# A change to a kernel

A Trainium2 kernel in raw Bass. Each change is traced through the code before it is run; then its result is given, and at the end why.

## The inputs

The reference program's inputs, by name, type and shape:

~~~text
x: float32 [1250, 1024]
src: int32 [40000]
dst: int32 [40000]
L0_gnn_W1: float32 [1024, 1024]
L0_gnn_b1: float32 [1024]
L0_gnn_gamma: float32 [1024]
L0_gnn_beta: float32 [1024]
L0_gnn_W2: float32 [1024, 1024]
L0_gnn_b2: float32 [1024]
L0_mix_Wq: float32 [1024, 1024]
L0_mix_Wk: float32 [1024, 1024]
L0_mix_Wv: float32 [1024, 1024]
L0_mix_proj: float32 [64, 256]
L0_mix_Wo: float32 [1024, 1024]
L0_mix_bo: float32 [1024]
L0_ffn_Wr: float32 [8, 1024]
L0_ffn_W1: float32 [8, 512, 1024]
L0_ffn_W2: float32 [8, 1024, 256]
~~~

## The kernel

This version passes the check below. Parts that the changes do not touch are left out, as marked.

~~~python
from contextlib import ExitStack
import numpy as np
import concourse.bass as bass
from concourse import mybir
F32 = mybir.dt.float32
F32R = mybir.dt.float32r
# ... lines 7 to 12 stand in the diff
N, D = 1250, 1024
T = 125
NT = N // T
KD = D // 128
CW = 418
NP = 3 * CW
# ... lines 19 to 22 left out
NG = NCH // GC
HEADS, DH, FEAT = 16, 64, 256
PAIRS = HEADS // 2
EXP, FF = 8, 256
BN_EPS, LN_EPS, ATT_EPS = 1e-5, 1e-5, 1e-8
COMBOS = ((0, 0), (0, 1), (1, 0))
def slab_steps():
    s = [("H", 1, f) for f in range(KD)] + [("H", 2, f) for f in range(KD)]
    s += [("V", 0), ("K", 0), ("Q", 0)]
# ... lines 32 to 39 stand in the diff
def steps():
    o = [("LNA",)]
    for b in range(NT):
        o.append(("G", b))
# ... lines 44 to 51 left out
    def with_split(key):
        n = SLAB[key] + 1
        return ([("P", n)] if n < len(SLABS) else []) + [key]
# ... lines 55 to 70 left out
    for p in range(PAIRS):
        more = p + 1 < PAIRS
# ... lines 73 to 82 left out
    for f in range(KD):
        o += with_split(("O", f))
        if f:
            o.append(("OT", f - 1))
    o += [("OT", KD - 1), ("LN2",), ("FL", 0)]
    for j in range(NT):
# ... lines 89 to 120 stand in the diff
        small = lambda name, shape, dt=F32: ctx.enter_context(nc.sbuf_tensor(name, shape, dt))
        ident = small("ident", [128, 128])
        onesf = small("onesf", [128, 128])
        zeros = small("zeros", [128, 128], BF16)
# ... lines 125 to 138 left out
        nw = small("nw", [128, 6 * NT])
# ... lines 140 to 143 left out
        rstd = small("rstd", [T, NT])
        bst = small("bst", [128, 3 * 6])
        bmv = small("bmv", [128, 2])
        bsc = small("bsc", [128, 2])
# ... lines 148 to 153 stand in the diff
        BIG = 2 * KD * NP * 4
        big = [at("big_hi", 0, [128, KD, NP], F32R), at("big_lo", BIG // 2, [128, KD, NP], F32R)]
        slab_raw = [at(f"slab_raw{s}", BIG + 4096 * s, [128, KD * 128]) for s in range(2)]
        slab_p = [[at(f"slab_{'hl'[q]}{s}", BIG + 8192 + 8192 * s + 4096 * q, [128, KD, 128], F32R)
                   for q in range(2)] for s in range(2)]
        R = BIG + 24576
# ... lines 160 to 201 left out
        acc = at("acc", R, [T, NT, D])
        gnn_in = [at(f"gnn_in{s}", R + 40960 + 5024 * s, [128, NP]) for s in range(2)]
        otmp = [at(f"otmp{s}", R + 51008 + 5024 * s, [128, NP]) for s in range(2)]
# ... lines 205 to 234 stand in the diff
        oh_ready = [sem(f"oh_ready{j}") for j in range(GC)]
        oh_used = [sem(f"oh_used{j}") for j in range(GC)]
        diag_added = sem("diag_added")
# ... lines 238 to 263 left out
        gnn_landed = [sem(f"gnn_landed{s}") for s in range(2)]
        xr_landed = [sem(f"xr_landed{s}") for s in range(2)]
        ln2_var = sem("ln2_var")
# ... lines 267 to 275 stand in the diff
        dve_done = sem("dve_done")
        wr_zeroed = sem("wr_zeroed")
        wr_hi = sem("wr_hi")
# ... lines 279 to 281 left out
        def chunks(ap):
            return ap.rearrange("p (q c) -> p q c", c=CW)
        def cols(ps, rows_=128):
            return ps[:rows_, :].rearrange("p (q c) -> p q c", c=512)[:, :, :CW]
        def blocks(ps, n, w, rows_):
            return ps[:rows_, :n * 128].rearrange("p (j c) -> p j c", c=128)[:, :, :w]
# ... lines 288 to 293 left out
        def _(sp):
            sp.dma_start(dsti[:, :], dst_cols).then_inc(edges_in, 16)
            sp.dma_start(srci[:, :], src_cols).then_inc(edges_in, 16)
            sp.dma_start(grp_i[:, :], dst_groups).then_inc(edges_in, 16)
# ... lines 298 to 314 left out
            for k in ORDER:
# ... lines 316 to 320 left out
                elif k[0] == "LNB":
                    i = k[1]
                    sp.wait_ge(act_done, ACTED[k])
# ... lines 324 to 328 left out
                    sp.dma_start(xs_d[0].rearrange("f p (j c) -> j p f c", c=128)[i],
                                 x0t[i % 2][:, :].rearrange("p (f c) -> p f c", c=128)
                                 ).then_inc(x0_stored[i % 2], 16)
# ... lines 332 to 337 stand in the diff
                        load_xs(2, 0)
                        load_xs(2, 1)
                    if t + 2 < KD:
                        sp.wait_ge(dve_done, DVED[k])
                        load_xs(layer, t + 2)
                elif k[0] == "P":
                    n = k[1]
                    if n + 2 < len(SLABS):
                        sp.wait_ge(dve_done, DVED[k])
                        sp.dma_start(slab_raw[n % 2][:, :], slabs[n + 2]).then_inc(slab_landed[n % 2], 16)
                elif k[0] == "HT":
                    sp.wait_ge(act_done, ACTED[k])
                    sp.dma_start(xs_d[1][k[1]], hout[:, :]).then_inc(h_stored, 16)
                elif k[0] == "H" and k[1] == 2:
                    f = k[2]
                    sp.wait_ge(act_done, ACTED[k])
# ... lines 354 to 382 left out
                elif k[0] == "AP":
                    if k[1] + 2 < KD:
                        sp.wait_ge(dve_done, DVED[k])
                        sp.dma_start(at_in[k[1] % 2][:, :], at_d[k[1] + 2]).then_inc(at_landed[k[1] % 2], 16)
                elif k[0] == "O":
                    f = k[1]
                    if f + 2 < KD:
                        sp.wait_ge(dve_done, DVED[k])
                        sp.dma_start(gnn_in[f % 2][:, :], gnn_d[f + 2]).then_inc(gnn_landed[f % 2], 16)
                elif k[0] == "OT":
                    f = k[1]
                    if f + 2 < KD:
                        sp.wait_ge(dve_done, DVED[k])
                        sp.dma_start(x_in[f % 2][:, :, :],
                                     x.rearrange("(j p) (f c) -> f p j c", p=T, c=128)[f + 2]
# ... lines 398 to 416 stand in the diff
            pool.memset(onesf[:, :], 1.0).then_inc(memset_done, 1)
            pool.memset(eps[:, :], LN_EPS).then_inc(memset_done, 1)
            pool.memset(adj[:, :, N:NP].bitcast(F32), 0.0).then_inc(memset_done, 1)
            pool.memset(dinv_b[:, N:NP], 0.0).then_inc(memset_done, 1)
# ... lines 421 to 425 left out
            for k in ORDER:
                if k[0] == "G":
# ... lines 428 to 430 left out
                    pool.wait_ge(act_done, ACTED[k])
                    blk = cnt[b % 2][:, T * b:T * b + T]
                    pool.tensor_tensor(blk, blk, ident[:T, :T], ALU.add).then_inc(diag_added, 1)
                elif k[0] == "MP":
                    pool.wait_ge(dve_done, DVED[("XT", 0)])
# ... lines 436 to 440 left out
                elif k[0] == "LNB":
                    i = k[1]
                    pool.wait_ge(act_done, ACTED[k])
                    pool.wait_ge(pe_landed[i % 2], 16 * (i // 2 + 1))
                    if i >= 2:
# ... lines 446 to 451 stand in the diff
            def link(ins):
                links[0] += 1
                ins.then_inc(achain, 1)
                act.wait_ge(achain, links[0])
            def done(k, ins, free=True):
                ins.then_inc(act_done, 1)
            copy = lambda o, i, **kw: act.activation(o, i, ACT.Copy, **kw)
            for k in ORDER:
# ... lines 460 to 462 left out
                if kind in PSUM_KINDS:
                    u, s = FULL[k], slot_of(k)
                    ps = slot[s]
                    if kind not in ("Z", "VA"):
                        act.wait_ge(psum_full, u)
                if kind == "LNA":
                    for i in range(NT):
# ... lines 470 to 473 left out
                        ins = act.activation(xt[i % 2][:, :], dx[:, i, :], ACT.Square, accum_out=vsum[:, i:i + 1])
# ... lines 475 to 567 left out
                elif kind == "QP":
                    act.activation(chunks(qp_p[0][:, k[3], :]), cols(ps), ACT.Relu).then_inc(act_done, 1)
                elif kind == "AT":
# ... lines 571 to 574 left out
                    if p and h == 0:
                        act.wait_ge(dve_done, DVED[("RC", p - 1)])
                    o, a, b = 64 * h, 64 * h, 64 - 64 * h
                    copy(chunks(num[o:o + 64, :]), cols(ps)[a:a + 64])
                    ins = copy(chunks(nrm[o:o + 64, :]), cols(ps)[b:b + 64], bias=ATT_EPS)
                    ins.then_inc(act_done, 1)
                elif kind == "AP":
                    t = k[1]
                    act.wait_ge(at_landed[t % 2], 16 * (t // 2 + 1))
                    copy(big[0][:, t, :], at_in[t % 2][:, :]).then_inc(act_done, 1)
# ... lines 585 to 587 left out
                elif kind == "R":
                    copy(chunks(lgt[:, :]), cols(ps, 2 * EXP)).then_inc(act_done, 1)
                elif kind == "RT":
# ... lines 591 to 613 stand in the diff
            def link(ins):
                links[0] += 1
                ins.then_inc(chain, 1)
                dve.wait_ge(chain, links[0])
            def tt(o, a, b, op):
                return dve.tensor_tensor(o, a, b, op)
            def ts(o, a, s1, op0, s2=None, op1=None):
                return dve.tensor_scalar(o, a, s1, s2, op0, op1) if op1 is not None else \
                    dve.tensor_scalar(o, a, s1, None, op0)
# ... lines 623 to 661 left out
            for k in ORDER:
# ... lines 663 to 794 left out
                elif kind == "OT":
                    f = k[1]
                    dve.wait_ge(psum_full, u)
# ... lines 798 to 800 left out
                elif kind == "LN2":
                    dve.wait_ge(dve_done, DVED[("OT", KD - 1)])
# ... lines 803 to 806 left out
                    ts(nw[:T, 0:NT], l2mv[:, 1:2 * NT:2], LN_EPS, ALU.add).then_inc(ln2_var, 1)
                    dve.wait_ge(ln2_std, 1)
                    dve.wait_ge(ln2_var, 1)
                    link(newton(rstd[:, :], nw[:T, 0:NT], std[:T, :], NT, T, nw[:, NT:3 * NT]))
                elif kind == "FL":
# ... lines 812 to 817 stand in the diff
                    dve.wait_ge(act_done, ACTED[k])
                    dve.wait_ge(const_in, 16 * 4)
                    l_, rk, rt = lg[:, :, :], rank[:, :, :], rtmp[:, :, :]
                    two = lg2[:, :].rearrange("p (j e) -> p j e", e=2 * EXP)
# ... lines 822 to 832 left out
                    m1, m2, df, ex, w1, w2_ = (rsm[:, NT * i:NT * i + NT] for i in range(6))
# ... lines 834 to 837 left out
                    tt(df, m2, m1, ALU.subtract).then_inc(exp_in, 1)
                    dve.wait_ge(exp_out, 1)
                    link(ts(w2_, ex, 1.0, ALU.add))
                    link(dve.reciprocal(w1, w2_))
                    link(tt(w2_, ex, w1, ALU.mult))
# ... lines 843 to 874 stand in the diff
                u = FULL[k] - 1
                if u >= 2:
                    before = UNITS[u - 2]
# ... lines 878 to 885 stand in the diff
                        ten.wait_ge(act_done, ACTED[before])
            def slab_product(k, ps):
                n = SLAB[k]
                ten.wait_ge(dve_done, DVED[("P", n)])
                w = slab_p[n % 2]
                for kt in range(KD):
                    if k[0] == "O" and k[1] == 0:
                        ten.wait_ge(dve_done, DVED[("AP", kt)])
                    for c, (a, b) in enumerate(COMBOS):
                        for q in range(3):
                            mm = ten.matmul(ps[:, 512 * q:512 * q + CW], w[a][:, kt, :],
# ... lines 897 to 900 left out
            for k in ORDER:
# ... lines 902 to 907 left out
                if kind == "G":
# ... lines 909 to 924 left out
                    for to, at_, w in span:
                        mm = ten.matmul(ps[:T, to:to + w], zeros[:T, :T], iota_t[:, at_:at_ + w],
                                        start=False, stop=True, skip_group_check=True)
                    start = end
                elif kind == "GT":
                    b = k[1]
                    ten.wait_ge(diag_added, b + 1)
                    for j in range(NT):
                        mm = ten.transpose(ps[:T, 128 * j:128 * j + T], cnt[b % 2][:, T * j:T * j + T],
                                           ident[:T, :T])
                elif kind == "DB":
                    ten.wait_ge(diag_ready, 1)
                    for j in range(NT):
                        mm = ten.matmul(ps[:, 128 * j:128 * j + T], onesf[:T, :], diag[:, j, :],
                                        start=True, stop=True)
                elif kind == "Z":
                    _, layer, t = k
                    ten.wait_ge(dve_done, DVED[("ZP", layer, t)])
                    for j in range(NT):
                        for a in range(2):
                            for q in range(3):
# ... lines 946 to 960 stand in the diff
                        src_t = htmp[k[1] % 2]
                        ten.wait_ge(act_done, ACTED[("H", 1, k[1])])
                    elif kind == "VT":
                        src_t = vt
                        ten.wait_ge(act_done, ACTED[("V", k[1])])
                    else:
                        src_t = otmp[k[1] % 2]
                        ten.wait_ge(dve_done, DVED[("O", k[1])])
                    for j in range(NT):
                        mm = ten.transpose(ps[:T, 128 * j:128 * j + 128], src_t[:, T * j:T * j + T], ident[:, :])
                elif kind in ("XT", "FT"):
# ... lines 972 to 975 left out
                    else:
                        src_t = flat[i % 2]
                        ten.wait_ge(dve_done, DVED[("FL", i)])
                    for j in range(KD):
                        mm = ten.transpose(ps[:, 128 * j:128 * j + T], src_t[:, 128 * j:128 * j + 128],
# ... lines 981 to 1017 left out
                elif kind == "AT":
                    p, h = k[1], k[2]
                    ten.wait_ge(dve_done, DVED[("S", p)])
                    ten.wait_ge(dve_done, DVED[("QP", p, h, 1)])
                    for f in range(2):
                        for c, (a, b) in enumerate(COMBOS):
                            for q in range(3):
                                mm = ten.matmul(ps[:, 512 * q:512 * q + CW], s_p[a][:, h, f, :],
                                                qp_p[b][:, f, CW * q:CW * q + CW],
                                                start=(f == 0 and c == 0), stop=(f == 1 and c == 2))
                elif kind == "R":
                    ten.wait_ge(dve_done, DVED[("FT", NT - 1)])
                    for kt in range(KD):
                        for a in range(2):
                            for q in range(3):
                                mm = ten.matmul(ps[:, 512 * q:512 * q + CW],
                                                wr_p[a][:, 2 * EXP * kt:2 * EXP * kt + 128],
                                                big[a][:, kt, CW * q:CW * q + CW],
                                                start=(kt == 0 and a == 0), stop=(kt == KD - 1 and a == 1))
                elif kind == "RT":
                    ten.wait_ge(act_done, ACTED[("R",)])
# ... lines 1039 to 1058 stand in the diff
    ang = (pos * div).astype(np.float32)
    return np.stack([np.sin(ang), np.cos(ang)], axis=-1).reshape(N, D).astype(np.float32)
def kernel(x, src, dst, L0_gnn_W1, L0_gnn_b1, L0_gnn_gamma, L0_gnn_beta, L0_gnn_W2, L0_gnn_b2,
# ... lines 1062 to 1065 left out
    def columns(w):
        return np.asarray(w).reshape(KD, 128, KD, 128).transpose(2, 1, 0, 3).reshape(KD, 128, D)
    by_name = {("H", 1): columns(L0_gnn_W1), ("H", 2): columns(L0_gnn_W2), "V": columns(L0_mix_Wv),
# ... lines 1069 to 1077 stand in the diff
    arrays = {
        "x": f(x),
        "src_cols": f(src).reshape(NCH, CH).T, "dst_cols": f(dst).reshape(NCH, CH).T,
# ... lines 1081 to 1088 left out
        "group_no": np.concatenate([
            np.stack([np.arange(NG) + 1, NG - np.arange(NG)], axis=1),
            np.tile(np.arange(NT) * T, (NG, 1)), np.tile(np.arange(NT) * T + T, (NG, 1))], axis=1
        ).astype(np.float32),
# ... lines 1093 to 1104 stand in the diff
~~~

## The check

Each version is built for the chip and then run in the instruction-level simulator with its race detector on. The run must end, and the outputs must be finite and agree with the reference within bounds. A version can fail by a data race, a semaphore race, a deadlock, NaN or inf, wrong values, a read of memory that it has not written, or a refusal by the build. The simulator fills memory that was never written with NaN and refuses most reads of bytes that still belong to an earlier tile. The race detector takes semaphore waits and drains, with what follows from them, as order. Queue order serves between TensorE's matmuls and transposes, except in the row-tile case below; on another engine it does not order a compute instruction's write after an earlier compute instruction's read, whatever the distance. It also counts as data races, when nothing orders them, two engines on one PSUM bank and 32-partition quadrant, reads included; two matmuls from different row tiles of one tiling mode into one bank and quadrant; and two Pool instructions in which different Q7 cores both read or both write the same 16 partitions, the cores being counted from each operand's start partition. A wait on an engine's compute instruction covers its earlier compute instructions. Most reads of SBUF or PSUM bytes last written under another tensor's name are refused, padding included.

## Change 1, to the kernel above

~~~diff
--- before.py
+++ after.py
@@ -7,6 +7,7 @@
 BF16 = mybir.dt.bfloat16
 F16 = mybir.dt.float16
 I32 = mybir.dt.int32
+U32 = mybir.dt.uint32
 ALU = mybir.AluOpType
 ACT = mybir.ActivationFunctionType
 AX = mybir.AxisListType
@@ -32,8 +33,6 @@
     for p in range(1, PAIRS):
         s += [("K", p), ("Q", p), ("V", p)]
     s += [("O", f) for f in range(KD)]
-    for e in range(EXP):
-        s += [("GA", e, 0), ("VA", e, 0), ("GA", e, 1), ("VA", e, 1)]
     return s
 SLABS = slab_steps()
 SLAB = {k: n for n, k in enumerate(SLABS)}
@@ -89,32 +88,51 @@
         if j + 1 < NT:
             o.append(("FL", j + 1))
         o.append(("FT", j))
-    o += [("R",), ("RT",), ("W2P", 0)]
-    for e in range(EXP):
-        o += with_split(("GA", e, 0))
-        if e:
-            o += [("OUT", e - 1, j) for j in range(NT)] + [("W2P", e)]
-        for key in (("VA", e, 0), ("GA", e, 1), ("VA", e, 1)):
-            o += with_split(key)
-    o += [("OUT", EXP - 1, j) for j in range(NT)]
+    o += [("R",), ("RT",), ("PX",)]
     return o
 ORDER = steps()
 PSUM_KINDS = {"G", "GT", "DB", "Z", "H", "HT", "XT", "V", "VT", "K", "Q", "KK", "QP", "AT",
-              "O", "OT", "FT", "R", "RT", "S", "GA", "VA", "OUT"}
-ACT_KINDS = PSUM_KINDS - {"O", "OT", "OUT"} | {"P", "ZP", "KC", "AP", "W2P", "LNB", "MP"}
+              "O", "OT", "FT", "R", "RT", "PX", "S"}
+ACT_KINDS = PSUM_KINDS - {"O", "OT", "PX"} | {"P", "ZP", "KC", "AP", "LNB", "MP"}
 DVE_KINDS = {"ZP", "Z", "P", "XT", "VT", "K", "Q", "KK", "S", "QP", "RC", "AP", "O", "OT",
-             "FL", "FT", "RT", "W2P", "MP", "VA", "OUT"}
-def numbered(kinds):
-    return {k: n + 1 for n, k in enumerate(k for k in ORDER if k[0] in kinds)}
+             "FL", "FT", "RT", "PX", "MP"}
+def numbered(kinds, order=ORDER):
+    return {k: n + 1 for n, k in enumerate(k for k in order if k[0] in kinds)}
 FULL = numbered(PSUM_KINDS)
 ACTED = numbered(ACT_KINDS)
 DVED = numbered(DVE_KINDS)
 def slot_of(key):
     return (FULL[key] - 1) % 2
-def freed(key):
-    return (FULL[key] - 1) // 2 + 1
-def build(nc, x, src_cols, dst_cols, dst_groups, slabs, w2, wr, proj, feat_rows, consts, group_no, tie,
-          iota, pe, out):
+RT_ = 105
+NRT = 4
+CAP = NRT * RT_
+ROUNDS = -(-N // CAP)
+HALVES = FF // 128
+WS = 2 * HALVES
+NWS = EXP * WS
+def round_steps():
+    o = [("WP", 0), ("WP", 1), ("LS", 0), ("LS", 1), ("W2P", 0)] + [("XE", 0, i) for i in range(NRT)]
+    for e in range(EXP):
+        for n, key in enumerate((("GA", e, 0), ("VA", e, 0), ("GA", e, 1), ("VA", e, 1))):
+            m = WS * e + n + 2
+            o += [("WP", m)] if m < NWS else []
+            o.append(key)
+            if e + 1 < EXP and n >= 2:
+                o.append(("XE", e + 1, n - 2))
+        if e + 1 < EXP:
+            o += [("XE", e + 1, i) for i in range(2, NRT)] + [("W2P", e + 1)]
+        o += [("LS", e + 2)] if e + 2 < EXP else []
+        o += [("OUT", e, i) for i in range(NRT)]
+    return o
+ROUND = round_steps()
+WIDE = numbered({"XE", "OUT"}, ROUND)
+NARROW = numbered({"GA", "VA"}, ROUND)
+R_FULL = numbered({"XE", "OUT", "GA", "VA", "LS"}, ROUND)
+R_ACT = numbered({"WP", "W2P", "XE", "GA", "VA", "OUT"}, ROUND)
+R_DVE = numbered({"WP", "W2P", "XE", "VA", "LS"}, ROUND)
+WIDE_KEYS, NARROW_KEYS = list(WIDE), list(NARROW)
+def build(nc, x, src_cols, dst_cols, dst_groups, slabs, w1, w2, wr, proj, feat_rows, consts, group_no, tie,
+          iota, pe, blank, before, places, tokens, out):
     ctx = ExitStack()
     with ctx:
         sem = lambda name: ctx.enter_context(nc.semaphore(name))
@@ -148,6 +166,12 @@
         l2st = small("l2st", [T, 2 * 6])
         l2mv = small("l2mv", [T, 2 * NT])
         rw = small("rw", [T, NT * EXP])
+        place_no = small("place_no", [RT_, NRT])
+        token = [small(f"token{s}", [RT_, NRT], U32) for s in range(3)]
+        share = [small(f"share{s}", [RT_, NRT]) for s in range(3)]
+        ls_a = small("ls_a", [RT_, NRT])
+        ls_b = small("ls_b", [RT_, NRT])
+        rounds_n = small("rounds_n", [1, 1], I32)
         base = (nc.sbuf_base + 31) // 32 * 32
         def at(name, off, shape, dt=F32):
             return nc.alloc_sbuf_tensor_at(name, shape, dt, offset=base + off)
@@ -205,30 +229,51 @@
         x_in = [at(f"x_in{s}", R + 61056 + 5120 * s, [T, NT, 128]) for s in range(2)]
         at_in = [at(f"at_in{s}", R + 71296 + 5024 * s, [128, NP]) for s in range(2)]
         flat = [at(f"flat{s}", R + 40960 + 4096 * s, [T, D]) for s in range(2)]
-        a_p = [at(f"a_{'hl'[q]}", R + 40960 + 10048 * q, [128, 2, NP], F32R) for q in range(2)]
-        sil = at("sil", R + 61056, [128, NP])
-        actt = at("actt", R + 66080, [128, NP])
-        w2_raw = at("w2_raw", R + 71104, [128, 2, D])
-        w2_p = [at(f"w2_{'hl'[q]}", R + 79296 + 8192 * q, [128, 2, D], F32R) for q in range(2)]
         lg = at("lg", R + 61056, [T, NT, EXP])
-        lgt = at("lgt", R + 40960, [2 * EXP, NP])
-        lg2 = at("lg2", R + 45984, [T, NT * 2 * EXP])
+        lgt = at("lgt", R + 71680, [2 * EXP, NP])
+        lg2 = at("lg2", R + 76800, [T, NT * 2 * EXP])
         cmp_gt = at("cmp_gt", R + 61376, [T, NT, EXP * EXP])
         cmp_ge = at("cmp_ge", R + 66080, [T, NT, EXP * EXP])
         tie_t = at("tie_t", R + 95680, [T, EXP * EXP])
         rank = at("rank", R + 95936, [T, NT, EXP])
         rsm = at("rsm", R + 96256, [T, 8 * NT])
         rtmp = at("rtmp", R + 96576, [T, NT, EXP])
+        xe_p = [[at(f"xe_{'hl'[q]}{s}", 26880 * s + 13440 * q, [128, KD, CAP], F32R) for q in range(2)]
+                for s in range(2)]
+        ws_p = [[at(f"ws_{'hl'[q]}{s}", 53760 + 8192 * s + 4096 * q, [128, KD, 128], F32R)
+                 for q in range(2)] for s in range(3)]
+        pos = at("pos", 78336, [T, NT * EXP])
+        rec = at("rec", 78656, [T, NT, EXP, 6], BF16)
+        ws_raw = [at(f"ws_raw{s}", BIG + 4096 * s, [128, KD * 128]) for s in range(4)]
+        w2_raw = at("w2_raw", BIG + 16384, [128, 2, D])
+        xg = [at(f"xg{s}", R + 16384 * s, [RT_, NRT, D]) for s in range(2)]
+        y = [at(f"y{i}", R + 32768 + 4096 * i, [RT_, D]) for i in range(NRT)]
+        w2_p = [[at(f"w2_{'hl'[q]}{s}", R + 49152 + 16384 * s + 8192 * q, [128, 2, D], F32R)
+                 for q in range(2)] for s in range(2)]
+        a_p = [at(f"a_{'hl'[q]}", R + 81920 + 3360 * q, [128, 2, CAP], F32R) for q in range(2)]
+        sil = at("sil", R + 88640, [128, CAP])
+        actt = at("actt", R + 90336, [128, CAP])
+        hit = at("hit", R + 92032, [T, NT, CAP], BF16)
+        place_iota = at("place_iota", R + 100448, [T, CAP], F16)
+        before_t = at("before_t", R + 101312, [T, 2 * T], F16)
+        sel = at("sel", R + 101824, [T, NT * EXP], F16)
+        tok_t = at("tok_t", R + 97280, [T, NT, 3])
         slot = [ctx.enter_context(nc.psum_tensor(f"slot{s}", [128, 1536], F32)) for s in range(2)]
         kvb = ctx.enter_context(nc.psum_tensor("kvb", [128, 512], F32))
+        lsb = ctx.enter_context(nc.psum_tensor("lsb", [128, 512], F32))
+        wide = [ps_[:, 0:1024] for ps_ in slot]
+        narrow = [slot[0][:, 1024:1024 + CAP], slot[1][:, 1024:1024 + CAP], kvb[:, :CAP]]
         xn_d = nc.dram_tensor("xn_d", [N, D], F32, kind="Internal").ap()
         xs_d = [nc.dram_tensor(f"xs_d{i}", [KD, T, NT * 128], F32, kind="Internal").ap() for i in range(2)]
         gnn_d = nc.dram_tensor("gnn_d", [KD, 128, NP], F32, kind="Internal").ap()
         at_d = nc.dram_tensor("at_d", [KD, 128, NP], F32, kind="Internal").ap()
+        flat_d = nc.dram_tensor("flat_d", [N + CAP, D], F32, kind="Internal").ap()
         const_in = sem("const_in")
         edges_in = sem("edges_in")
         memset_done = sem("memset_done")
         chain = sem("chain")
+        round_chain = sem("round_chain")
+        sel_ready = sem("sel_ready")
         bounds_ready = sem("bounds_ready")
         keys_ready = sem("keys_ready")
         keys_max = sem("keys_max")
@@ -267,9 +312,22 @@
         ln2_std = sem("ln2_std")
         exp_in = sem("exp_in")
         exp_out = sem("exp_out")
+        blanks_in = sem("blanks_in")
+        lists_in = sem("lists_in")
+        flat_stored = [sem(f"flat_stored{s}") for s in range(2)]
+        x2_stored = sem("x2_stored")
+        rounds_ready = sem("rounds_ready")
+        ws_landed = [sem(f"ws_landed{s}") for s in range(4)]
         w2_landed = sem("w2_landed")
+        hits_ready = sem("hits_ready")
+        gathered = [sem(f"gathered{s}") for s in range(2)]
         act_made = sem("act_made")
-        out_stored = sem("out_stored")
+        sp_passed = sem("sp_passed")
+        pool_passed = sem("pool_passed")
+        added = sem("added")
+        expert_full = sem("expert_full")
+        expert_act = sem("expert_act")
+        expert_dve = sem("expert_dve")
         psum_full = sem("psum_full")
         slot_free = [sem(f"slot_free{s}") for s in range(2)]
         act_done = sem("act_done")
@@ -332,6 +390,8 @@
                 elif k[0] == "DEG":
                     load_xs(1, 0)
                     load_xs(1, 1)
+                    sp.dma_start(flat_d[N:N + CAP, :], blank).then_inc(blanks_in, 16)
+                    sp.dma_start(out[N:N + CAP, :], blank).then_inc(blanks_in, 16)
                 elif k[0] == "ZP":
                     _, layer, t = k
                     if layer == 2 and t == 0:
@@ -398,19 +458,36 @@
                                      ).then_inc(xr_landed[f % 2], 16)
                     if f == KD - 1:
                         sp.wait_ge(dve_done, DVED[k])
-                        sp.dma_start(w2_raw[:, :, :].rearrange("p a c -> p (a c)"), w2[0]).then_inc(w2_landed, 16)
                         sp.dma_start(tie_t[:, :], tie).then_inc(const_in, 16)
-                elif k[0] == "W2P":
-                    e = k[1]
-                    if e + 1 < EXP:
-                        sp.wait_ge(dve_done, DVED[k])
-                        sp.dma_start(w2_raw[:, :, :].rearrange("p a c -> p (a c)"), w2[e + 1]
-                                     ).then_inc(w2_landed, 16)
-                elif k[0] == "OUT" and k[1] == EXP - 1:
-                    j = k[2]
+                        sp.dma_start(place_iota[:, :], iota[:, 0:CAP]).then_inc(lists_in, 16)
+                        sp.dma_start(before_t[:, :], before).then_inc(lists_in, 16)
+                        sp.dma_start(place_no[:, :], places).then_inc(lists_in, 16)
+                        sp.dma_start(tok_t[:, :, :].rearrange("p j c -> p (j c)"), tokens).then_inc(lists_in, 16)
+                        for j in range(NT):
+                            sp.dma_start(out[T * j:T * j + T, :], acc[:, j, :]).then_inc(x2_stored, 16)
+                elif k[0] == "FL":
+                    j = k[1]
                     sp.wait_ge(dve_done, DVED[k])
-                    sp.dma_start(out[T * j:T * j + T, :], acc[:, j, :]).then_inc(out_stored, 16)
-            sp.wait_ge(out_stored, 16 * NT)
+                    sp.dma_start(flat_d[T * j:T * j + T, :], flat[j % 2][:, :]).then_inc(flat_stored[j % 2], 16)
+            sp.wait_ge(rounds_ready, 1)
+            rounds = sp.value_load(rounds_n[0:1, 0:1], min_val=1, max_val=ROUNDS)
+            with sp.Fori(0, rounds) as r:
+                def load_ws(m):
+                    sp.dma_start(ws_raw[m % 4][:, :], w1[m]).then_inc(ws_landed[m % 4], 16)
+                def load_w2(e):
+                    sp.dma_start(w2_raw[:, :, :].rearrange("p a c -> p (a c)"), w2[e]).then_inc(w2_landed, 16)
+                for m in range(4):
+                    load_ws(m)
+                load_w2(0)
+                for k in ROUND:
+                    if k[0] == "WP" and k[1] + 4 < NWS:
+                        sp.wait_ge(expert_dve, r * len(R_DVE) + R_DVE[k])
+                        load_ws(k[1] + 4)
+                    elif k[0] == "W2P" and k[1] + 1 < EXP:
+                        sp.wait_ge(expert_dve, r * len(R_DVE) + R_DVE[k])
+                        load_w2(k[1] + 1)
+                sp.wait_ge(expert_dve, (r + 1) * len(R_DVE))
+                sp.sem_inc(sp_passed, 1)
         @block.gpsimd
         def _(pool):
             pool.memset(zeros[:, :], 0.0).then_inc(memset_done, 1)
@@ -446,6 +523,35 @@
                         pool.wait_ge(x0_stored[i % 2], 16 * (i // 2))
                     pool.tensor_tensor(x0t[i % 2][:, :], xn[i % 2][:, :], pet[i % 2][:, :], ALU.add
                                        ).then_inc(x0_ready, 1)
+            pool.wait_ge(blanks_in, 32)
+            pool.wait_ge(x2_stored, 16 * NT)
+            for s in range(2):
+                pool.wait_ge(flat_stored[s], 16 * NT // 2)
+            pool.wait_ge(rounds_ready, 1)
+            rounds = pool.value_load(rounds_n[0:1, 0:1], min_val=1, max_val=ROUNDS)
+            with pool.Fori(0, rounds) as r:
+                def gather(e):
+                    pool.wait_ge(expert_dve, r * len(R_DVE) + R_DVE[("LS", e)])
+                    if e >= 2:
+                        pool.wait_ge(expert_full, r * len(R_FULL) + R_FULL[("XE", e - 2, NRT - 1)])
+                    pool.sem_inc(pool_passed, 1)
+                    for i in range(NRT):
+                        pool.indirect_dma_start(xg[e % 2][:, i, :], None, flat_d,
+                                                bass.IndirectOffsetOnAxis(ap=token[e % 3][:, i:i + 1], axis=0)
+                                                ).then_inc(gathered[e % 2], 16)
+                gather(0)
+                gather(1)
+                for e in range(EXP):
+                    if e + 2 < EXP:
+                        gather(e + 2)
+                    if e:
+                        pool.wait_ge(added, r * (16 * NRT * EXP) + 16 * NRT * e)
+                    for i in range(NRT):
+                        pool.wait_ge(expert_act, r * len(R_ACT) + R_ACT[("OUT", e, i)])
+                        pool.sem_inc(pool_passed, 1)
+                        pool.indirect_dma_start(out, bass.IndirectOffsetOnAxis(ap=token[e % 3][:, i:i + 1], axis=0),
+                                                y[i][:, :], None, compute_op=ALU.add).then_inc(added, 16)
+                pool.wait_ge(added, (r + 1) * (16 * NRT * EXP))
         @block.scalar
         def _(act):
             links = [0]
@@ -591,23 +697,53 @@
                     copy(lg2[:, :], ps[:T, :NT * 2 * EXP]).then_inc(act_done, 1)
                     act.wait_ge(exp_in, 1)
                     act.activation(rsm[:, 3 * NT:4 * NT], rsm[:, 2 * NT:3 * NT], ACT.Exp).then_inc(exp_out, 1)
-                elif kind == "W2P":
-                    e = k[1]
-                    act.wait_ge(w2_landed, 16 * (e + 1))
-                    if e:
-                        act.wait_ge(psum_full, FULL[("OUT", e - 1, NT - 1)])
-                    copy(w2_p[0][:, :, :], w2_raw[:, :, :]).then_inc(act_done, 1)
-                elif kind == "GA":
-                    e, t = k[1], k[2]
-                    if e == 0 and t == 0:
-                        act.wait_ge(dve_done, DVED[("RT",)])
-                    elif 2 * e + t:
-                        act.wait_ge(act_made, 2 * e + t)
-                    act.activation(chunks(sil[:, :]), cols(ps), ACT.Silu).then_inc(act_done, 1)
-                elif kind == "VA":
-                    e, t = k[1], k[2]
-                    act.wait_ge(act_made, 2 * e + t + 1)
-                    copy(a_p[0][:, t, :], actt[:, :]).then_inc(act_done, 1)
+            act.wait_ge(rounds_ready, 1)
+            rounds = act.value_load(rounds_n[0:1, 0:1], min_val=1, max_val=ROUNDS)
+            with act.Fori(0, rounds) as r:
+                def full(k):
+                    act.wait_ge(expert_full, r * len(R_FULL) + R_FULL[k])
+                for k in ROUND:
+                    kind = k[0]
+                    if kind == "WP":
+                        m = k[1]
+                        act.wait_ge(ws_landed[m % 4], r * (16 * NWS // 4) + 16 * (m // 4 + 1))
+                        if m >= 3:
+                            full(NARROW_KEYS[m - 3])
+                        copy(ws_p[m % 3][0][:, :, :], ws_raw[m % 4][:, :].rearrange("p (k c) -> p k c", c=128)
+                             ).then_inc(expert_act, 1)
+                    elif kind == "W2P":
+                        e = k[1]
+                        act.wait_ge(w2_landed, r * (16 * EXP) + 16 * (e + 1))
+                        if e >= 2:
+                            full(("OUT", e - 2, NRT - 1))
+                        copy(w2_p[e % 2][0][:, :, :], w2_raw[:, :, :]).then_inc(expert_act, 1)
+                    elif kind == "XE":
+                        e, i = k[1:]
+                        full(k)
+                        copy(xe_p[e % 2][0][:, :, RT_ * i:RT_ * i + RT_],
+                             blocks(wide[(WIDE[k] - 1) % 2], KD, RT_, 128)).then_inc(expert_act, 1)
+                    elif kind == "GA":
+                        n = 2 * k[1] + k[2]
+                        full(k)
+                        if n:
+                            act.wait_ge(act_made, r * (2 * EXP) + n)
+                        act.activation(sil[:, :], narrow[(NARROW[k] - 1) % 3], ACT.Silu
+                                       ).then_inc(expert_act, 1)
+                    elif kind == "VA":
+                        e, t = k[1:]
+                        n = 2 * e + t
+                        act.wait_ge(act_made, r * (2 * EXP) + n + 1)
+                        if e and t == 0:
+                            full(("OUT", e - 1, NRT - 1))
+                        copy(a_p[0][:, t, :], actt[:, :]).then_inc(expert_act, 1)
+                    elif kind == "OUT":
+                        e, i = k[1:]
+                        full(k)
+                        if e:
+                            act.wait_ge(added, r * (16 * NRT * EXP) + 16 * NRT * e)
+                        copy(y[i][:, :], wide[(WIDE[k] - 1) % 2][:RT_, :], scale=share[e % 3][:, i:i + 1]
+                             ).then_inc(expert_act, 1)
+                act.wait_ge(added, (r + 1) * (16 * NRT * EXP))
         @block.vector
         def _(dve):
             links = [0]
@@ -812,6 +948,7 @@
                     j = k[1]
                     if j >= 2:
                         dve.wait_ge(psum_full, FULL[("FT", j - 2)])
+                        dve.wait_ge(flat_stored[j % 2], 16 * (j // 2))
                     ts(flat[j % 2][:, :], acc[:, j, :], l2mv[:, 2 * j:2 * j + 1], ALU.subtract,
                        rstd[:, j:j + 1], ALU.mult).then_inc(dve_done, 1)
                 elif kind == "RT":
@@ -843,32 +980,100 @@
                     bc = lambda a: a.unsqueeze(2).to_broadcast([T, NT, EXP])
                     rw3 = rw[:, :].rearrange("p (j e) -> p j e", e=EXP)
                     ts(rt, rk, 1.0, ALU.is_equal)
+                    ts(sel[:, :], rk.rearrange("p j e -> p (j e)"), 1.5, ALU.is_lt).then_inc(sel_ready, 1)
                     link(ts(rw3, rk, 0.0, ALU.is_equal))
                     tt(rt, rt, bc(w2_), ALU.mult)
                     link(tt(rw3, rw3, bc(w1), ALU.mult))
                     tt(rw3, rw3, rt, ALU.add).then_inc(dve_done, 1)
-                elif kind == "W2P":
-                    dve.wait_ge(act_done, ACTED[k])
-                    tt(w2_p[1][:, :, :], w2_raw[:, :, :], w2_p[0][:, :, :].bitcast(F32), ALU.subtract
-                       ).then_inc(dve_done, 1)
-                elif kind == "VA":
-                    e, t = k[1], k[2]
+                elif kind == "PX":
                     dve.wait_ge(psum_full, u)
-                    dve.wait_ge(act_done, ACTED[("GA", e, t)])
-                    tt(chunks(actt[:, :]), cols(ps), chunks(sil[:, :]), ALU.mult).then_inc(act_made, 1)
-                    dve.wait_ge(act_done, ACTED[k])
-                    tt(a_p[1][:, t, :], actt[:, :], a_p[0][:, t, :].bitcast(F32), ALU.subtract
-                       ).then_inc(dve_done, 1)
-                elif kind == "OUT":
-                    e, j = k[1], k[2]
-                    dve.wait_ge(psum_full, u)
-                    if e:
-                        dve.wait_ge(dve_done, DVED[("OUT", e - 1, j)])
-                    else:
-                        dve.wait_ge(dve_done, DVED[("RT",)])
-                    dve.scalar_tensor_tensor(out=acc[:, j, :], in0=ps[:T, :D],
-                                             scalar=rw[:, j * EXP + e:j * EXP + e + 1],
-                                             in1=acc[:, j, :], op0=ALU.mult, op1=ALU.add).then_inc(dve_done, 1)
+                    dve.wait_ge(dve_done, DVED[("RT",)])
+                    rt = rtmp[:, :, :].rearrange("p j e -> p (j e)")
+                    link(ts(rt, rank[:, :, :].rearrange("p j e -> p (j e)"), 1.5, ALU.is_gt,
+                            float(4 * CAP * ROUNDS), ALU.mult))
+                    tt(pos[:, :], rt, ps[:T, 0:NT * EXP], ALU.add)
+                    longest, more = nw[0:1, 0:1], nw[0:1, 1:2]
+                    link(dve.tensor_reduce(longest, ps[0:1, 512:512 + EXP], AX.X, ALU.max))
+                    link(ts(more, longest, float(CAP), ALU.is_gt, 1.0, ALU.add))
+                    for n in range(2, ROUNDS):
+                        link(dve.scalar_tensor_tensor(out=more, in0=longest, scalar=float(CAP * n), in1=more,
+                                                      op0=ALU.is_gt, op1=ALU.add))
+                    dve.tensor_copy(rounds_n[:, :], more).then_inc(rounds_ready, 1)
+                    r3 = rec[:, :, :, :].rearrange("p j e c -> p (j e) c")
+                    for c in range(3):
+                        dve.tensor_copy(rec[:, :, :, c], tok_t[:, :, c:c + 1].to_broadcast([T, NT, EXP]))
+                    link(dve.tensor_copy(r3[:, :, 3], rw[:, :]))
+                    link(tt(rt, rw[:, :], r3[:, :, 3], ALU.subtract))
+                    link(dve.tensor_copy(r3[:, :, 4], rt))
+                    link(tt(rt, rt, r3[:, :, 4], ALU.subtract))
+                    dve.tensor_copy(r3[:, :, 5], rt).then_inc(dve_done, 1)
+            dve.wait_ge(rounds_ready, 1)
+            dve.wait_ge(dve_done, DVED[("PX",)])
+            rounds = dve.value_load(rounds_n[0:1, 0:1], min_val=1, max_val=ROUNDS)
+            with dve.Fori(0, rounds) as r:
+                r_links = [0]
+                LINKS = 7 * EXP + 1
+                def r_link(ins):
+                    r_links[0] += 1
+                    ins.then_inc(round_chain, 1)
+                    dve.wait_ge(round_chain, r * LINKS + r_links[0])
+                def acted(k):
+                    dve.wait_ge(expert_act, r * len(R_ACT) + R_ACT[k])
+                for k in ROUND:
+                    kind = k[0]
+                    if kind == "WP":
+                        m = k[1]
+                        acted(k)
+                        tt(ws_p[m % 3][1][:, :, :].rearrange("p k c -> p (k c)"), ws_raw[m % 4][:, :],
+                           ws_p[m % 3][0][:, :, :].bitcast(F32).rearrange("p k c -> p (k c)"), ALU.subtract
+                           ).then_inc(expert_dve, 1)
+                    elif kind == "W2P":
+                        p_ = w2_p[k[1] % 2]
+                        acted(k)
+                        tt(p_[1][:, :, :], w2_raw[:, :, :], p_[0][:, :, :].bitcast(F32), ALU.subtract
+                           ).then_inc(expert_dve, 1)
+                    elif kind == "LS":
+                        e = k[1]
+                        if e:
+                            dve.wait_ge(expert_full, r * len(R_FULL) + R_FULL[("LS", e - 1)])
+                            dve.wait_ge(expert_dve, r * len(R_DVE) + R_DVE[("LS", e - 1)])
+                        for j in range(NT):
+                            c = EXP * j + e
+                            ins = ts(hit[:, j, :], place_iota[:, :], pos[:, c:c + 1], ALU.is_equal)
+                        ins.then_inc(hits_ready, 1)
+                        dve.wait_ge(expert_full, r * len(R_FULL) + R_FULL[k])
+                        if e >= 3:
+                            dve.wait_ge(added, r * (16 * NRT * EXP) + 16 * NRT * (e - 2))
+                        got = lsb[:RT_, 0:8 * NRT].rearrange("p (i c) -> p i c", c=8)
+                        r_link(ts(ls_a[:, :], got[:, :, 0], -1.0, ALU.mult, 1.0, ALU.add))
+                        r_link(tt(ls_a[:, :], ls_a[:, :], place_no[:, :], ALU.mult))
+                        r_link(tt(ls_a[:, :], ls_a[:, :], got[:, :, 1], ALU.add))
+                        r_link(dve.scalar_tensor_tensor(out=ls_a[:, :], in0=got[:, :, 2], scalar=float(T),
+                                                        in1=ls_a[:, :], op0=ALU.mult, op1=ALU.add))
+                        r_link(dve.tensor_copy(ls_b[:, :], got[:, :, 5]))
+                        r_link(tt(ls_b[:, :], ls_b[:, :], got[:, :, 4], ALU.add))
+                        r_link(tt(share[e % 3][:, :], ls_b[:, :], got[:, :, 3], ALU.add))
+                        dve.tensor_copy(token[e % 3][:, :], ls_a[:, :]).then_inc(expert_dve, 1)
+                    elif kind == "XE":
+                        e, i = k[1:]
+                        acted(k)
+                        at_ = slice(RT_ * i, RT_ * i + RT_)
+                        tt(xe_p[e % 2][1][:, :, at_], blocks(wide[(WIDE[k] - 1) % 2], KD, RT_, 128),
+                           xe_p[e % 2][0][:, :, at_].bitcast(F32), ALU.subtract).then_inc(expert_dve, 1)
+                    elif kind == "VA":
+                        e, t = k[1:]
+                        n = 2 * e + t
+                        dve.wait_ge(expert_full, r * len(R_FULL) + R_FULL[k])
+                        acted(("GA", e, t))
+                        if n:
+                            dve.wait_ge(expert_dve, r * len(R_DVE) + R_DVE[("VA", (n - 1) // 2, (n - 1) % 2)])
+                        tt(actt[:, :], narrow[(NARROW[k] - 1) % 3], sil[:, :], ALU.mult
+                           ).then_inc(act_made, 1)
+                        acted(k)
+                        tt(a_p[1][:, t, :], actt[:, :], a_p[0][:, t, :].bitcast(F32), ALU.subtract
+                           ).then_inc(expert_dve, 1)
+                r_link(ts(pos[:, :], pos[:, :], float(CAP), ALU.subtract))
+                dve.wait_ge(added, (r + 1) * (16 * NRT * EXP))
         @block.tensor
         def _(ten):
             def free_slot(k):
@@ -878,8 +1083,6 @@
                     if before[0] in LAST_READER_DVE:
                         if before[0] == "Z":
                             ten.wait_ge(z_scaled, (before[1] - 1) * KD + before[2] + 1)
-                        elif before[0] == "VA":
-                            ten.wait_ge(act_made, 2 * before[1] + before[2] + 1)
                         else:
                             ten.wait_ge(dve_done, DVED[before])
                     else:
@@ -946,15 +1149,13 @@
                                 mm = ten.matmul(ps[:, 512 * q:512 * q + CW], xs_p[t % 2][a][:, j, :],
                                                 adj[:, j, CW * q:CW * q + CW],
                                                 start=(j == 0 and a == 0), stop=(j == NT - 1 and a == 1))
-                elif kind in ("H", "V", "K", "Q", "O", "GA", "VA"):
+                elif kind in ("H", "V", "K", "Q", "O"):
                     if kind == "H" and k[2] == 0:
                         ten.wait_ge(dve_done, DVED[("Z", k[1], KD - 1)])
                     if kind == "Q" and k[1] == 0:
                         ten.wait_ge(dve_done, DVED[("MP",)])
                     if kind == "V" and k[1] == 0:
                         ten.wait_ge(dve_done, DVED[("XT", NT - 1)])
-                    if kind == "GA" and k[1] == 0 and k[2] == 0:
-                        ten.wait_ge(dve_done, DVED[("FT", NT - 1)])
                     mm = slab_product(k, ps)
                 elif kind in ("HT", "VT", "OT"):
                     if kind == "HT":
@@ -1039,20 +1240,89 @@
                     for j in range(NT):
                         mm = ten.transpose(ps[:T, 2 * EXP * j:2 * EXP * j + 2 * EXP], lgt[:, T * j:T * j + T],
                                            ident[:2 * EXP, :2 * EXP])
-                elif kind == "OUT":
-                    e, j = k[1], k[2]
-                    if j == 0:
-                        ten.wait_ge(dve_done, DVED[("VA", e, 1)])
-                        ten.wait_ge(dve_done, DVED[("W2P", e)])
-                    for f in range(2):
-                        for c, (a, b) in enumerate(COMBOS):
-                            for q in range(2):
-                                mm = ten.matmul(ps[:T, 512 * q:512 * q + 512], a_p[a][:, f, T * j:T * j + T],
-                                                w2_p[b][:, f, 512 * q:512 * q + 512],
-                                                start=(f == 0 and c == 0), stop=(f == 1 and c == 2))
+                elif kind == "PX":
+                    ten.wait_ge(sel_ready, 1)
+                    ten.wait_ge(lists_in, 16 * 4)
+                    ten.matmul(ps[:T, 0:NT * EXP], before_t[:, 0:T], sel[:, :], start=True, stop=False,
+                               skip_group_check=True)
+                    for j in range(NT - 1):
+                        ten.matmul(ps[:T, EXP * (j + 1):NT * EXP].rearrange("p (j e) -> p j e", e=EXP),
+                                   before_t[:, T:],
+                                   sel[:, EXP * j:EXP * j + EXP].unsqueeze(1).to_broadcast([T, NT - 1 - j, EXP]),
+                                   start=False, stop=(j == NT - 2), skip_group_check=True)
+                    for j in range(NT):
+                        mm = ten.matmul(ps[:T, 512:512 + EXP], before_t[:, T:], sel[:, EXP * j:EXP * j + EXP],
+                                        start=(j == 0), stop=(j == NT - 1))
                 mm.then_inc(psum_full, 1)
+            ten.wait_ge(rounds_ready, 1)
+            ten.wait_ge(dve_done, DVED[("PX",)])
+            rounds = ten.value_load(rounds_n[0:1, 0:1], min_val=1, max_val=ROUNDS)
+            with ten.Fori(0, rounds) as r:
+                def dved(k):
+                    ten.wait_ge(expert_dve, r * len(R_DVE) + R_DVE[k])
+                def acted(k):
+                    ten.wait_ge(expert_act, r * len(R_ACT) + R_ACT[k])
+                for k in ROUND:
+                    kind = k[0]
+                    if kind in ("XE", "OUT"):
+                        n = WIDE[k] - 1
+                        ps = wide[n % 2]
+                        if n >= 2:
+                            before_ = WIDE_KEYS[n - 2]
+                            (dved if before_[0] == "XE" else acted)(before_)
+                    if kind == "LS":
+                        e = k[1]
+                        ten.wait_ge(hits_ready, r * EXP + e + 1)
+                        if e:
+                            dved(("LS", e - 1))
+                        for j in range(NT):
+                            for i in range(NRT):
+                                mm = ten.matmul(lsb[:RT_, 8 * i:8 * i + 6], hit[:, j, RT_ * i:RT_ * i + RT_],
+                                                rec[:, j, e, :], start=(j == 0 and i == 0), stop=(j == NT - 1),
+                                                skip_group_check=True)
+                    elif kind == "XE":
+                        e, i = k[1:]
+                        if i == 0:
+                            ten.wait_ge(gathered[e % 2], r * (16 * NRT * EXP // 2) + 16 * NRT * (e // 2 + 1))
+                        for j in range(KD):
+                            mm = ten.transpose(ps[:, 128 * j:128 * j + RT_], xg[e % 2][:, i, 128 * j:128 * j + 128],
+                                               ident[:RT_, :RT_])
+                    elif kind in ("GA", "VA"):
+                        m = NARROW[k] - 1
+                        ps = narrow[m % 3]
+                        if m >= 3:
+                            before_ = NARROW_KEYS[m - 3]
+                            if before_[0] == "GA":
+                                acted(before_)
+                            else:
+                                ten.wait_ge(act_made, r * (2 * EXP) + 2 * before_[1] + before_[2] + 1)
+                        dved(("WP", m))
+                        if kind == "GA" and k[2] == 0:
+                            dved(("XE", k[1], NRT - 1))
+                        w, xe = ws_p[m % 3], xe_p[k[1] % 2]
+                        for kt in range(KD):
+                            for c, (a, b) in enumerate(COMBOS):
+                                mm = ten.matmul(ps, w[a][:, kt, :], xe[b][:, kt, :],
+                                                start=(kt == 0 and c == 0), stop=(kt == KD - 1 and c == 2))
+                    elif kind == "OUT":
+                        e, i = k[1:]
+                        if i == 0:
+                            dved(("VA", e, 1))
+                            dved(("W2P", e))
+                        for f in range(HALVES):
+                            for c, (a, b) in enumerate(COMBOS):
+                                for q in range(2):
+                                    mm = ten.matmul(ps[:RT_, 512 * q:512 * q + 512],
+                                                    a_p[a][:, f, RT_ * i:RT_ * i + RT_],
+                                                    w2_p[e % 2][b][:, f, 512 * q:512 * q + 512],
+                                                    start=(f == 0 and c == 0), stop=(f == 1 and c == 2))
+                    else:
+                        continue
+                    mm.then_inc(expert_full, 1)
+                ten.wait_ge(expert_act, (r + 1) * len(R_ACT))
+                ten.wait_ge(expert_dve, (r + 1) * len(R_DVE))
 UNITS = [k for k in ORDER if k[0] in PSUM_KINDS]
-LAST_READER_DVE = {"Z", "XT", "FT", "VT", "K", "Q", "KK", "QP", "S", "O", "OT", "VA", "OUT"}
+LAST_READER_DVE = {"Z", "XT", "FT", "VT", "K", "Q", "KK", "QP", "S", "O", "OT", "PX"}
 def encoding():
     pos = np.arange(N, dtype=np.float32)[:, None]
     div = np.exp(np.arange(0, D, 2, dtype=np.float32) * np.float32(-np.log(10000.0) / D)).astype(np.float32)
@@ -1069,9 +1339,8 @@
                "K": columns(L0_mix_Wk), "Q": columns(L0_mix_Wq), "O": columns(L0_mix_Wo)}
     w1 = np.asarray(L0_ffn_W1).reshape(EXP, 2, 2, 128, KD, 128).transpose(0, 1, 2, 5, 4, 3)
     w1 = w1.reshape(EXP, 2, 2, 128, D)
+    w1 = np.stack([w1[key[1], int(key[0] == "GA"), key[2]] for key in NARROW_KEYS])
     def slab(key):
-        if key[0] in ("GA", "VA"):
-            return w1[key[1], int(key[0] == "GA"), key[2]]
         return by_name[key[:2] if key[0] == "H" else key[0]][key[-1]]
     f = np.asarray
     as_cols = lambda v: f(v).reshape(KD, 128).T
@@ -1093,12 +1362,18 @@
         "tie": np.tile(np.tril(np.ones((EXP, EXP), np.float32), -1).reshape(1, -1), (T, 1)),
         "iota": np.tile(np.arange(N, dtype=np.float16)[None], (T, 1)),
         "pe": encoding(),
+        "w1": w1,
+        "blank": np.zeros((CAP, D), np.float32),
+        "before": np.concatenate([np.triu(np.ones((T, T)), 1), np.ones((T, T))], axis=1).astype(np.float16),
+        "places": (N + np.arange(CAP)).reshape(NRT, RT_).T.astype(np.float32),
+        "tokens": np.stack([np.ones((T, NT)), np.tile(np.arange(T)[:, None], (1, NT)),
+                            np.tile(np.arange(NT), (T, 1))], axis=2).reshape(T, NT * 3).astype(np.float32),
     }
     arrays = {k: np.ascontiguousarray(v) for k, v in arrays.items()}
     nc = bacc.Bacc("TRN2", target_bir_lowering=False, num_devices=1)
     args = {k: nc.dram_tensor(k + "_dram", v.shape, mybir.dt.from_np(v.dtype), kind="ExternalInput").ap()
             for k, v in arrays.items()}
-    out = nc.dram_tensor("out_dram", (N, D), F32, kind="ExternalOutput").ap()
+    out = nc.dram_tensor("out_dram", (N + CAP, D), F32, kind="ExternalOutput").ap()
     build(nc, **args, out=out)
     r = run_bass_kernel_spmd(nc, [{k + "_dram": v for k, v in arrays.items()}], core_ids=[0])
-    return r.results[0]["out_dram"]
+    return r.results[0]["out_dram"][:N]
~~~

### Trace

1. Hunks in order.
 - Steps: the GA/VA/W2P/OUT expert phases leave `ORDER` and one `PX` enters. `ROUND` is the body of a run-time loop of at most `ROUNDS = ceil(1250/420) = 3` rounds.
 - Buffers: `lgt` and `lg2` move. New names include `xe_p`, `ws_p`, `pos`, `rec`, `ws_raw`, `xg`, `y`, `w2_p`, `hit`, `place_iota`, `before_t`, `sel` and `tok_t`. PSUM gains `lsb` and the `wide`/`narrow` views. DRAM gains `flat_d`, and `out` grows to 1670 rows.
 - SP: blank rows, lists, the `acc` store, the `flat` stores and the weight loop. Pool: gathers and scatter-adds.
 - ACT, DVE and PE: `PX` and the round body. Host: arrays and the final slice.

2. PSUM. `slot0` and `slot1` are three banks each, `kvb` one and `lsb` one, which makes eight. `wide` takes the first two banks of each slot; `narrow` takes the third bank of each plus `kvb`, 420 columns within 512. No wide view shares a bank with a narrow one.

3. SBUF overlaps. BIG = 2·8·1254·4 = 80256.
 - `xe_p` ends at 4·13440 = 53760, `ws_p` at 78336, `pos` at 78656, `rec` at 79616, all inside `big`.
 - From R: `xg` to 32768, `y` to 49152, `w2_p` to 81920, `a_p` to 88640, `sil` to 90320, `actt` to 92016, `hit` to 100432, `place_iota` to 101288, `before_t` to 101812, `sel` to 101984.
 - `tok_t` at 97280 lies inside `hit`. Its readers are the `PX` copies, and DVE does `dve.wait_ge(dve_done, DVED[("PX",)])` before writing `hit`. `rank` and `rtmp` there are likewise last read in `PX`.
 - The full partition total depends on left-out allocations and cannot be formed.

4. Are old tenants finished before the loop writes? `rounds_ready` follows the DVE wait on PX's `psum_full`, which covers the matmuls of R that read `big`. `xg` and `y[0..1]` lie on `acc`, still being stored to `out`. Pool waits `x2_stored` 160 and both `flat_stored` at 80 before any gather, and ACT's first `y` write follows OUT, XE and `gathered`. `lgt` no longer lies on `flat`, so the flat stores do not meet it.

5. PX arithmetic. `triu(..., 1)` as the stationary operand counts earlier selected tokens in the tile, and the ones block adds tile j to all later tiles. The first matmul, `start=True`, covers all 80 columns, so later ones accumulate. Unselected entries get 4·420·3 = 5040, still 4200 in a third round, above 419. `more` counts thresholds 420 and 840, giving 1 to 3 rounds. The weight is cut into three bf16 parts; token indices up to 124 are exact in bf16.

6. `lsb`: only `j == 0 and i == 0` has `start=True`. The Trainium skill's PSUM page says such a matmul clears the bits of the whole bank over the written quadrants, and later matmuls overwrite where a bit is clear. The groups i = 1..3 use disjoint columns and the same 105 partitions, so their first write overwrites and the rest add. PE's `dved(("LS", e - 1))` stands before the next clear.

7. Token lists. For an empty place `ls_a` = place_no = 1250 + 105i + p, a distinct blank row, with share 0. For a filled one it is p + 125j. The blank rows of `flat_d` and `out` are waited for with `blanks_in` 32.

8. Round counts. R_DVE has 32 WP, 8 W2P, 32 XE, 16 VA, 8 LS = 96, with one increment each. `LINKS` is 7·8+1: seven `r_link` calls per LS and one for `pos`. `ws_landed[m%4]` rises 128 per round, matching `16*NWS//4`; `gathered` rises 256 per parity; `added` rises 512.

9. Can the weight ring be overtaken? Load m+4 waits for DVE's WP m, after both readers of `ws_raw`. WP m for m = 3 waits `full(NARROW_KEYS[0])`, the last reader of `ws_p[0]`. m = 31 is emitted before narrow index 29 and waits for 28, already earlier in the order.

10. Deadlock between lists and scatters? LS 3 waits `added` 64. Scatter 0 needs pool past gather 2, which needs LS 2, emitted in phase 0 with no `added` wait, and OUT 0. LS 3 comes in phase 1, after OUT 0 on PE and ACT. LS 7 waits 320, which is experts 0 to 4, while gather 7 on pool follows scatter 4. ACT's OUT e waits scatter e-1; that scatter follows gather e+1, whose LS stands in phase e-1. No cycle.

11. WAR checks. `token[e%3]` and `share[e%3]` reuse at e waits scatter e-3, which follows the ACT read. `xg` reuse waits XE e-2. `sil` waits `act_made` n; `actt` is rewritten after DVE's own earlier read through `expert_dve` and after ACT through `acted(k)`. `a_p` waits OUT e-1. `hit` waits PE's LS e-1. `pos` is lowered after LS 7's matmul, hence after every `hit` read of it.

12. Round boundary: ACT, DVE and Pool wait all of `added`, PE waits all ACT and DVE counts, SP waits all DVE counts. Each reuse at a round's start falls under these.

13. Do scatter-adds collide? The DMA page of the Trainium skill says repeated rows in one DMA, and accumulates in flight on the same bytes, lose additions. Within an expert all 420 rows differ, by step 7. Between experts, where a token may repeat, `pool.wait_ge(added, ... 16 * NRT * e)` separates them. Four scatters of one expert are in flight on disjoint rows.

14. Operand legality: Pool touches no PSUM, matmul outputs stay at most 512 columns, and XE's odd width 105 is read by fp32 copies. ACT's `scale=share` is a per-partition pointer, which the skill allows. PE and DVE never share a bank in flight: XE's DVE read follows ACT's, and the reuse waits DVE.

15. Weighing: no fault has been followed to a failure. The riskiest new access is the concurrent scatter-add into `out`, closed by distinct place rows and the `added` wait per expert. Residual doubt rests on the unseen space total and on how the detector sees indirect rows. The forecast is a pass.

Verdict before the run: it passes the check (chance of passing: 75 in 100).

### Result

The version passed the check.

## Why change 1 passed

A near version failed with a data race:

~~~text
RaceCondition: Single-core race (core 0)
WRITE(rtmp_141) without proper synchronization with prior op READ(rtmp_141) which is DVE instruction #1239, but this WRITE is only synchronized with DVE instructions through #1238.
Prior Instruction I-4552 : DVE TensorTensor wait:S[chain]>=143 out=[dt.float32@rw_set:[[80, 125], [1, 80]]] in=[dt.float32@rw_set:[[80, 125], [1, 80]], dt.float32@rtmp_141_set:[[80, 125], [1, 80]]] op=AluOpType.add  update:S[dve_done]++1
[cut]
~~~

From that version to this one:

~~~diff
--- before.py
+++ after.py
@@ -988,4 +988,5 @@
                 elif kind == "PX":
                     dve.wait_ge(psum_full, u)
+                    dve.wait_ge(dve_done, DVED[("RT",)])
                     rt = rtmp[:, :, :].rearrange("p j e -> p (j e)")
                     link(ts(rt, rank[:, :, :].rearrange("p j e -> p (j e)"), 1.5, ALU.is_gt,
@@ -1036,4 +1037,5 @@
                         if e:
                             dve.wait_ge(expert_full, r * len(R_FULL) + R_FULL[("LS", e - 1)])
+                            dve.wait_ge(expert_dve, r * len(R_DVE) + R_DVE[("LS", e - 1)])
                         for j in range(NT):
                             c = EXP * j + e
@@ -1041,4 +1043,6 @@
                         ins.then_inc(hits_ready, 1)
                         dve.wait_ge(expert_full, r * len(R_FULL) + R_FULL[k])
+                        if e >= 3:
+                            dve.wait_ge(added, r * (16 * NRT * EXP) + 16 * NRT * (e - 2))
                         got = lsb[:RT_, 0:8 * NRT].rearrange("p (i c) -> p i c", c=8)
                         r_link(ts(ls_a[:, :], got[:, :, 0], -1.0, ALU.mult, 1.0, ALU.add))
@@ -1062,4 +1066,6 @@
                         dve.wait_ge(expert_full, r * len(R_FULL) + R_FULL[k])
                         acted(("GA", e, t))
+                        if n:
+                            dve.wait_ge(expert_dve, r * len(R_DVE) + R_DVE[("VA", (n - 1) // 2, (n - 1) % 2)])
                         tt(actt[:, :], narrow[(NARROW[k] - 1) % 3], sil[:, :], ALU.mult
                            ).then_inc(act_made, 1)
~~~

The change adds a second user of `rtmp`. In RT the last instruction, `tt(rw3, rw3, rt, ALU.add).then_inc(dve_done, 1)`, reads it, and PX then overwrites it on the same engine through `link(ts(rt, ...`. The stated check decides the case: on DVE, queue order does not order a write after an earlier read, so a wait or an explicit drain must.

The wait `dve.wait_ge(psum_full, u)` does not supply that order. PE starts PX on `sel_ready`, which is incremented before that last add. The line that closes the pair is `dve.wait_ge(dve_done, DVED[("RT",)])`.

The near version lacks that line. Its message names the read as DVE instruction #1239, a TensorTensor add that waits for `chain` 143, reads `rtmp_141` and updates `dve_done`. These are the operands and the increment of the RT add. The write was synchronized only through #1238, likely the linked multiply before it. The message does not print the writing instruction, which is likely the first `ts` of PX.

Within the rounds, the scatter-adds stay apart by distinct rows inside one expert and by the `added` wait between experts. The simulator run shows no more than that this version meets the check; a chip was not run.

The trace in hindsight. The forecast was right. Steps 6 to 13 decided it: the bank clears, the list rows, the counts, the ring reuse and the scatter order recount correctly (96 DVE steps, 57 links, 512 on `added`, 320 for LS 7). One detail is false: step 1 counts `w2_p` among the new names, though the old code already had it and the change moves and doubles it.

One gap: step 3 treats `rtmp` as last read in PX before `hit` covers it, but no step asks whether the PX write of `rtmp` follows the RT read. That pair is the one that failed in the near version, and `dve.wait_ge(dve_done, DVED[("RT",)])` closes it.

Step 3 says that the space total rests on left-out allocations. The pass settles that doubt, and in the simulator the step 15 doubt about indirect rows.

To carry over. When a change reuses a scratch buffer in a new phase on VectorE, find the last earlier read of it on that engine and check that some wait or an explicit drain covers that very instruction, since a semaphore raised one or two instructions earlier does not.
